# A change to a kernel

A Trainium2 kernel in raw Bass. Each change is traced through the code before it is run; then its result is given, and at the end why.

## The inputs

From the reference program:

~~~python
kernel_name = 'mk_xattn_ffn_d1_seqx_r4_0d4963'
~~~

The reference program's inputs, by name, type and shape:

~~~text
x: float32 [16, 128, 256]
ctx_1024: float32 [16, 128, 256]
L0_xattn_Wq_w: float32 [256, 256]
L0_xattn_Wq_b: float32 [256]
L0_xattn_Wk_w: float32 [256, 256]
L0_xattn_Wk_b: float32 [256]
L0_xattn_Wv_w: float32 [256, 256]
L0_xattn_Wv_b: float32 [256]
L0_xattn_Wo_w: float32 [256, 256]
L0_xattn_Wo_b: float32 [256]
L0_ffn_wqkv: float32 [2, 256, 1536]
L0_ffn_q_scale: float32 [2, 64]
L0_ffn_k_scale: float32 [2, 64]
L0_ffn_wo: float32 [2, 512, 256]
L0_ffn_ln_g: float32 [2, 256]
L0_ffn_ln_b: float32 [2, 256]
L0_ffn_w1: float32 [2, 256, 1364]
L0_ffn_b1: float32 [2, 1364]
L0_ffn_w2: float32 [2, 682, 256]
L0_ffn_b2: float32 [2, 256]
~~~

## The kernel

This version passes the check below. Parts that the changes do not touch are left out, as marked.

~~~python
import concourse.bass as bass
from concourse import mybir
from concourse.alu_op_type import AluOpType as ALU
from contextlib import ExitStack
import numpy as np
B, S, D = 16, 128, 256
P = 128
C2 = D // P
XH, XD = 16, 16
DEPTH, H, HD = 2, 8, 64
INNER = H * HD
C4 = INNER // P
HID = int(D * 4 * 2 / 3)
# ... lines 14 to 16 left out
PAIRS = B // 2
QPB = 4
QPP = 2 * QPB
WQKV = C2 * 3 * INNER
WATT = WQKV + C4 * D
W1N = C2 * NM * P
WFFN = W1N + (MFULL + 1) * D
GT = 4
GROUPS = B // GT
# ... lines 26 to 28 left out
class Step:
# ... lines 30 to 36 left out
    def times(self, k, plus=0):
        return k * self.c + plus if self.j is None else self.j * (2 * k) + (k * self.c + plus)
    def half(self, k, plus=0):
        return k * (self.c // 2) + plus if self.j is None else self.j * k + (k * (self.c // 2) + plus)
    def within(self, lo, hi):
        return self.j is not None or lo <= self.c < hi
class Signals:
    def __init__(self, sem):
# ... lines 45 to 65 left out
        self.ffn_w_made = sem("ffn_w_made")
        self.b1_product = sem("b1_product")
        self.b1_made = sem("b1_made")
# ... lines 69 to 74 stand in the diff
        self.rstd_ready = sem("rstd_ready")
        self.z_ready = sem("z_ready")
        self.zT_ready = sem("zT_ready")
# ... lines 78 to 84 left out
        self.V_ready = sem("V_ready")
# ... lines 86 to 90 left out
        self.QM_ready = sem("QM_ready")
# ... lines 92 to 100 left out
        self.xout_ready = sem("xout_ready")
# ... lines 102 to 119 left out
        self.q_ready = sem("q_ready")
        self.k_ready = sem("k_ready")
        self.v_ready = sem("v_ready")
# ... lines 123 to 126 left out
        self.qk_ab_ready = sem("qk_ab_ready")
# ... lines 128 to 130 left out
        self.v_lo_ready = sem("v_lo_ready")
# ... lines 132 to 141 left out
        self.max_ready = sem("max_ready")
        self.scores_ready = sem("scores_ready")
        self.exp_done = sem("exp_done")
        self.E_ready = sem("E_ready")
        self.p1_ready = sem("p1_ready")
        self.p2_ready = sem("p2_ready")
# ... lines 148 to 164 left out
        self.ffn_out_ready = sem("ffn_out_ready")
        self.y_ffn_ready = sem("y_ffn_ready")
        self.b2_added = sem("b2_added")
def wait(engine, semaphore, value):
    if not (isinstance(value, int) and value <= 0):
        engine.wait_ge(semaphore, value)
# ... lines 171 to 183 left out
def program(nc, x, ctx, wx, bx, bo, watt, scales, rot, wffn, lng, b1, b2, consts, out):
    fp32, f32r, bf16, fp16 = mybir.dt.float32, mybir.dt.float32r, mybir.dt.bfloat16, mybir.dt.float16
# ... lines 186 to 190 left out
    def sem(name):
        return held.enter_context(nc.semaphore(name))
    def f(ap):
        return ap.bitcast(fp32)
# ... lines 195 to 197 left out
    x_all = sb("x_all", [P, B, D])
    y_all = sb("y_all", [P, B, D])
    y_shift = sb("y_shift", [P, B, P])
    att_hi = sb("att_hi", [P, WATT], f32r)
    att_lo = sb("att_lo", [P, WATT], f32r)
# ... lines 203 to 205 left out
    rot_tab = sb("rot_tab", [P, 2, 2, HD])
    rot_scaled = sb("rot_scaled", [P, DEPTH, 2, 2, HD])
    bx_sb = sb("bx_sb", [P, 3, C2])
    bo_sb = sb("bo_sb", [P, D])
    b2_sb = sb("b2_sb", [P, DEPTH, D])
# ... lines 211 to 215 left out
    neg_half = sb("neg_half", [P, H * 2])
# ... lines 217 to 221 left out
    bn2 = sb("bn2", [P, 2, 6])
    mv2 = sb("mv2", [P, 2, 2])
    rstd2 = sb("rstd2", [P, 2])
# ... lines 225 to 236 stand in the diff
    QM_hi = [sx(f"QM_hi{i}", [P, C2, 2, 2, P], f32r) for i in range(2)]
    QM_lo = [sx(f"QM_lo{i}", [P, C2, 2, 2, P], f32r) for i in range(2)]
# ... lines 239 to 279 stand in the diff
        return sb(name, shape, dt, held_f)
    z4 = sf("z4", [P, GT, D])
    zf_hi, zf_lo = (sf(n, [P, C2, GT * P], f32r) for n in ("zf_hi", "zf_lo"))
# ... lines 283 to 286 left out
    bank = [held.enter_context(nc.psum_tensor(f"bank{i}", [P, 512], fp32)) for i in range(8)]
    g = Signals(sem)
    block = held.enter_context(nc.Block())
    def wx_part(t, n, c):
        return t[:, (n * C2 + c) * D:(n * C2 + c + 1) * D]
    def wqkv_part(t, c, n):
        return t[:, c * 3 * INNER + n * INNER:c * 3 * INNER + (n + 1) * INNER]
    def wo_part(t, c):
        return t[:, WQKV + c * D:WQKV + (c + 1) * D]
    def w1_part(t, c, m):
        return t[:, (c * NM + m) * P:(c * NM + m + 1) * P]
    def w2_part(t, m):
        return t[:, W1N + m * D:W1N + (m + 1) * D]
    wx_raw = y_all[:, 8:16, :].rearrange("p b d -> p (b d)")
    def hT(t, c):
        return t[:, c * (P + 1):c * (P + 1) + P]
# ... lines 303 to 308 left out
    FIRST = 1
    TILE0 = [l * B for l in range(DEPTH)]
    GRP0 = [l * GROUPS for l in range(DEPTH)]
    @block.sync
    def _(sp):
# ... lines 314 to 316 left out
        sp.dma_start(ctx_sb[0][:, :, :], ctx_dram[:, 0:2, :]).then_inc(g.ctx0_loaded, 16)
# ... lines 318 to 323 left out
        sp.dma_start(ctx_sb[1][:, :, :], ctx_dram[:, 2:4, :]).then_inc(g.ctx1_loaded, 16)
        sp.dma_start(stage[:, 0:WATT], watt[0]).then_inc(g.watt_loaded, 16)
        with sp.Fori(1, PAIRS // 2) as j:
            for slot in range(2):
                sp.wait_ge(g.cT_ready, j * 2 + (slot - 1))
                sp.dma_start(ctx_sb[slot][:, :, :], ctx_dram[:, bass.ds(j * 4 + 2 * slot, 2), :]
                             ).then_inc((g.ctx0_loaded, g.ctx1_loaded)[slot], 16)
        for l in range(DEPTH):
            sp.wait_ge(g.att_w_made, (l + 1) * PAIRS if l == 0 else PAIRS + GROUPS)
            sp.dma_start(stage[:, 0:WFFN], wffn[l]).then_inc(g.wffn_loaded, 16)
            with sp.Fori(0, B) as t:
                sp.wait_ge(g.y_att_ready, t + (TILE0[l] + 1))
                sp.dma_start(y_shift[1:P, bass.ds(t, 1), :], y_all[0:P - 1, bass.ds(t, 1), P:D]
# ... lines 337 to 341 left out
        with sp.Fori(0, GROUPS) as gr:
            sp.wait_ge(g.y_ffn_ready, gr * 2 + (2 * GRP0[DEPTH - 1] + 2 + FIRST))
# ... lines 344 to 347 left out
    def _(pe):
        def split_product(out_ap, l_hi, l_lo, r_hi, r_lo, first, last):
            nc.tensor.matmul(out_ap, l_hi, r_hi, start=first, stop=False)
            nc.tensor.matmul(out_ap, l_hi, r_lo, start=False, stop=False)
            return nc.tensor.matmul(out_ap, l_lo, r_hi, start=False, stop=last)
# ... lines 353 to 359 left out
        def project_z(h):
            pe.wait_ge(g.z_ready, h.times(1, 1))
            if h.j is None:
# ... lines 363 to 365 left out
            for b in range(2):
                for c in range(C2):
                    last = nc.tensor.transpose(v[:, c, b, :], z_sb[:, b, c * P:(c + 1) * P], ident)
# ... lines 369 to 372 left out
            for b in range(2):
                for c in range(C2):
                    last = nc.tensor.transpose(v[:, c, b, :], ctx_sb[h.slot][:, b, c * P:(c + 1) * P], ident)
            last.then_inc(g.cT_ready, 1)
        def project_qk(h, n, to, t_hi, t_lo):
            v = bank[to][:, :].rearrange("p (o n) -> p o n", o=C2)
            for o in range(C2):
                for c in range(C2):
                    last = split_product(
# ... lines 382 to 384 left out
        def project_q(h):
            if h.j is None and h.c == 0:
                pe.wait_ge(g.wx_lo_made, 4)
            pe.wait_ge(g.zT_lo_ready, h.times(1, 1))
            if h.j is None:
                wait(pe, g.q32_ready, h.c)
            wait(pe, g.xOT_lo_ready, h.times(1, -2))
            project_qk(h, 0, 2, zT_hi, zT_lo).then_inc(g.Q_ready, 1)
        def project_k(h):
            pe.wait_ge(g.cT_lo_ready, h.times(1, 1))
            pe.wait_ge(g.zT_lo_ready, h.times(1, 1))
            project_qk(h, 1, 0, cT_hi, cT_lo).then_inc(g.K_ready, 1)
        def project_v(h):
            pe.wait_ge(g.cT_lo_ready, h.times(1, 1))
            v = bank[1][:, :].rearrange("p (b n) -> p b n", b=2)
            for b in range(2):
                for c in range(C2):
                    last = split_product(v[:, b, :], cT_hi[:, c, b, :], cT_lo[:, c, b, :],
                                         wx_part(ffn_hi, 2, c), wx_part(ffn_lo, 2, c), c == 0, c == C2 - 1)
            last.then_inc(g.V_ready, 1)
# ... lines 405 to 415 left out
        def x_scores(p, q):
            b, r, n = q // QPB, q % QPB, q % 2
            if q == 0:
                pe.wait_ge(g.QM_ready, p.times(1, 1))
                pe.wait_ge(g.K_lo_ready, p.times(1, 1))
            pe.wait_ge(g.xmax_ready, p.times(QPP, q + 1))
            wait(pe, g.xE_ready, p.times(QPP, q - 1))
# ... lines 423 to 429 left out
        def x_weighted(p, q):
            b, r, n = q // QPB, q % QPB, q % 4
            if q == 0:
                pe.wait_ge(g.V_lo_ready, p.times(1, 1))
            if r == 0:
                wait(pe, g.xO_ready, p.times(2, b))
            pe.wait_ge(g.xp2_ready, p.times(QPP, q + 1))
            v = bank[7][:, 0:XH * (XD + 1)].rearrange("p (h n) -> p h n", h=XH)
            for c in range(C2):
                for e in range(2):
                    h, i = c * 8 + 2 * r + e, 2 * c + e
                    nc.tensor.matmul(v[:, h, :], x_p1[n][:, i, :], V_hi[p.slot][:, b, h, :], start=True, stop=False)
                    nc.tensor.matmul(v[:, h, :], x_p1[n][:, i, :], V_lo[p.slot][:, b, h, :], start=False, stop=False)
                    last = nc.tensor.matmul(v[:, h, :], x_p2[n][:, i, :], V_hi[p.slot][:, b, h, :], start=False, stop=True)
            last.then_inc(g.xPV_ready, 1)
        def x_transpose_o(t, h):
            pe.wait_ge(g.xO_ready, t.times(2, 2))
            if h is not None:
# ... lines 448 to 455 left out
        def x_output(t, h):
            pe.wait_ge(g.xOT_lo_ready, t.times(1, 1))
            if h is not None:
# ... lines 459 to 462 left out
            for b in range(2):
                for c in range(C2):
                    last = split_product(v[:, b, :], xOT_hi[:, c, b, :], xOT_lo[:, c, b, :],
                                         wx_part(ffn_hi, 3, c), wx_part(ffn_lo, 3, c), c == 0, c == C2 - 1)
            last.then_inc(g.xout_ready, 1)
# ... lines 468 to 470 left out
        def x_step(p):
            head, tail = p + 1, p + (-1)
            heads, tails = head.within(0, PAIRS), tail.within(0, PAIRS)
# ... lines 474 to 487 stand in the diff
                    if q == 0:
                        project_z(head)
# ... lines 490 to 495 left out
                if tails:
                    if q == 4:
# ... lines 498 to 503 stand in the diff
            if a.within(0, 1) and a.j is None:
                wait(pe, g.y_ffn_ready, t0 // B * 2 * GROUPS + FIRST)
                wait(pe, g.x_ready, PAIRS)
            if a.j is None:
                wait(pe, g.hT_lo_ready, t0 + a.c)
            wait(pe, g.y_att_ready, a.times(1, t0 - SKEW))
# ... lines 510 to 528 stand in the diff
            if h == 1:
                pe.wait_ge(g.qk_lo_ready, t.times(2, 2 * t0 + h))
            v = bank[3][:, :].rearrange("p (n j t) -> p n j t", n=2, j=2)
# ... lines 532 to 543 left out
            last = nc.tensor.matmul(bank[4][:, :], ident_bf[:, :], causal[:, :, :], start=False, stop=True,
                                    skip_group_check=True)
            last.then_inc(g.guess_ready, 1)
        def att_scores(t, t0, h):
            pe.wait_ge(g.qk_lo_ready, t.times(2, 2 * t0 + h + 1))
            pe.wait_ge(g.max_ready, t.times(2, 2 * t0 + h + 1))
            v = bank[5][:, :].rearrange("p (j e t) -> p j e t", j=2, e=2)
            kh, kl, qh, ql = (x[t.slot][h] for x in (k_hi, k_lo, qm_hi, qm_lo))
            for j in range(2):
                last = scores_less_max(v[:, j, :, :], kh[:, j, :], kl[:, j, :], qh[:, j, :, :], ql[:, j, :, :],
                                       nm[t.slot][h][:, 2 * j:2 * j + 2])
            last.then_inc(g.scores_ready, 1)
        def att_weighted(t, t0, h):
            if h == 0:
                pe.wait_ge(g.v_lo_ready, t.times(1, t0 + 1))
            pe.wait_ge(g.p2_ready, t.times(2, 2 * t0 + h + 1))
            wait(pe, g.O_ready, t.times(2, 2 * t0 + h))
            v = bank[6][:, 0:4 * (HD + 1)].rearrange("p (h n) -> p h n", h=4)
            for i in range(4):
                vh, vl = v_hi[t.slot][:, 4 * h + i, :], v_lo[t.slot][:, 4 * h + i, :]
                nc.tensor.matmul(v[:, i, :], p1[h][:, i, :], vh, start=True, stop=False)
                nc.tensor.matmul(v[:, i, :], p1[h][:, i, :], vl, start=False, stop=False)
                last = nc.tensor.matmul(v[:, i, :], p2[h][:, i, :], vh, start=False, stop=True)
            last.then_inc(g.PV_ready, 1)
# ... lines 568 to 576 left out
        def att_output(t, t0):
            pe.wait_ge(g.OT_lo_ready, t.times(1, t0 + 1))
            for c in range(C4):
                last = split_product(bank[7][:, 0:D], OT_hi[:, c, :], OT_lo[:, c, :],
                                     wo_part(att_hi, c), wo_part(att_lo, c), c == 0, c == C4 - 1)
            last.then_inc(g.att_out_ready, 1)
        def att_step(t0):
            def body(i):
                a, b, c, d = i + 2, i + 1, i, i + (-1)
# ... lines 586 to 608 stand in the diff
                    att_guess(b, t0, 0)
                    att_transpose_qk(b, t0, 1)
                if on(a + 1):
# ... lines 612 to 630 left out
        def ffn_up(gr, m):
# ... lines 632 to 636 left out
            for k in range(2 if m < MFULL else 1):
                for c in range(C2):
                    w = [w1_part(t, c, 2 * m + k) for t in (ffn_hi, ffn_lo)]
                    last = split_product(bank[a + k][:, :], w[0], w[1], zf_hi[:, c, :], zf_lo[:, c, :], c == 0, c == C2 - 1)
            last.then_inc(g.h_ready, 1)
        def ffn_down(gr):
            wait(pe, g.y_ffn_ready, gr * 2 + FIRST)
            for i in range(2):
                for t in range(2):
                    for m in range(MFULL + 1):
# ... lines 647 to 650 left out
                        last = split_product(bank[6 + i][:, t * D:(t + 1) * D], u_hi[rows, m, cols], u_lo[rows, m, cols],
                                             w2_part(ffn_hi, m)[rows, :], w2_part(ffn_lo, m)[rows, :], m == 0, m == MFULL)
                last.then_inc(g.ffn_out_ready, 1)
        for l in range(DEPTH):
            t0, g0 = TILE0[l], GRP0[l]
# ... lines 656 to 674 left out
    def _(act):
# ... lines 676 to 678 left out
        for n in range(4):
            cols = slice(n * 2 * D, (n + 1) * 2 * D)
            copy(ffn_hi[:, cols], wx_raw[:, cols]).then_inc(g.wx_hi_made, 1)
        act.wait_ge(g.vectors_loaded, 7 * 16)
        def x_exp(p, q):
            n = q % 4
            act.wait_ge(g.xscores_ready, p.times(QPP, q + 1))
            wait(act, g.xp2_ready, p.times(QPP, q - 3))
            nc.scalar.activation(x_E[n].rearrange("p i t -> p (i t)"), bank[5 + q % 2][:, :], ACT.Exp,
                                 scale=float(XD) ** -0.5).then_inc(g.xE_ready, 1)
            act.wait_ge(g.xE_ready, p.times(QPP, q + 1))
            wait(act, g.xPV_ready, p.times(QPP, q - 3))
            copy(x_p1[n][:, :, :], x_E[n]).then_inc(g.xp1_ready, 1)
        def x_step(p):
            head, tail = p + 1, p + (-1)
            heads, tails, here = head.within(0, PAIRS), tail.within(0, PAIRS), p.within(0, PAIRS)
            for q in range(QPP):
                if heads and q == 1:
                    act.wait_ge(g.zT_ready, head.times(1, 1))
                    wait(act, g.Q_ready, head.times(1))
                    copy(zT_hi[:, :, :, :].rearrange("p c b t -> p (c b t)"), bank[0][:, :]).then_inc(g.zT_hi_ready, 1)
                    act.wait_ge(g.cT_ready, head.times(1, 1))
                    wait(act, g.V_ready, head.times(1))
                    copy(cT_hi[:, :, :, :].rearrange("p c b t -> p (c b t)"), bank[1][:, :]).then_inc(g.cT_hi_ready, 1)
                if heads and q in (3, 4):
# ... lines 704 to 709 left out
                    for c in range(C2):
                        last = nc.scalar.activation((q32, k32)[n][:, c, :, :].rearrange("p b t -> p (b t)"),
                                                    bank[(2, 0)[n]][:, c * D:(c + 1) * D], ACT.Identity,
                                                    bias=bx_sb[:, n, c:c + 1])
                    last.then_inc((g.q32_ready, g.k32_ready)[n], 1)
                if tails and q == 5:
                    act.wait_ge(g.xOT_ready, tail.times(1, 1))
                    wait(act, g.xout_ready, tail.times(1))
                    for c in range(C2):
                        last = nc.scalar.activation(xOT_hi[:, c, :, :].rearrange("p b t -> p (b t)"),
                                                    bank[2][:, c * D:(c + 1) * D], ACT.Identity, bias=bx_sb[:, 2, c:c + 1])
                    last.then_inc(g.xOT_hi_ready, 1)
                if heads and q == 6:
                    act.wait_ge(g.V_ready, head.times(1, 1))
                    wait(act, g.xPV_ready, head.times(QPP, -QPP))
                    copy(V_hi[head.slot][:, :, :, 0:XD].rearrange("p b h n -> p (b h) n"),
                         bank[1][:, :].rearrange("p (h n) -> p h n", n=XD)).then_inc(g.V_hi_ready, 1)
                if here:
                    x_exp(p, q)
        run_steps(act, x_step, -1, PAIRS, 2, PAIRS - 3)
# ... lines 730 to 732 left out
        def att_hT(a, t0):
            act.wait_ge(g.yT_ready, a.times(1, t0 + 1))
            wait(act, g.v_ready, a.times(1, t0 - 1))
            copy(hT_out(hT_hi[a.slot]), bank[7][:, 0:D].rearrange("p (c t) -> p c t", c=C2)).then_inc(g.hT_hi_ready, 1)
        def att_squares(a, t0, n):
            act.wait_ge((g.q_ready, g.k_ready)[n], a.times(1, t0 + 1))
            wait(act, g.sums_done, a.times(2, 2 * t0 + n - 1))
            nc.scalar.activation(squares[:, n, :], bank[n][:, :], ACT.Square).then_inc(g.squares_ready, 1)
        def att_v(a, t0):
            act.wait_ge(g.v_ready, a.times(1, t0 + 1))
            wait(act, g.PV_ready, a.times(2, 2 * t0 - 2))
            copy(v_hi[a.slot][:, :, 0:HD], bank[2][:, :].rearrange("p (h n) -> p h n", h=H)).then_inc(g.v_hi_ready, 1)
        def att_qk_hi(t, t0, h):
# ... lines 746 to 748 left out
            for e in range(2):
                rows = slice(64 * e, 64 * e + 64)
                copy(qm_hi[t.slot][h][rows, :, e, :], v[rows, 0, :, :])
            copy(k_hi[t.slot][h][:, :, :], v[:, 1, :, :]).then_inc(g.qk_hi_ready, 1)
        def att_qk_bf(t, t0, h):
            wait(act, g.guess_ready, t.times(2, 2 * t0 + h))
            act.wait_ge(g.qk_hi_ready, t.times(2, 2 * t0 + h + 1))
            copy(qm_bf[:, :, :, :], f(qm_hi[t.slot][h][:, :, :, :]))
            copy(k_bf[:, :, :], f(k_hi[t.slot][h][:, :, :])).then_inc(g.qk_bf_ready, 1)
        def att_exp(t, t0, h):
            act.wait_ge(g.scores_ready, t.times(2, 2 * t0 + h + 1))
            wait(act, g.p2_ready, t.times(2, 2 * t0 + h - 1))
            nc.scalar.activation(E[h][:, :, :].rearrange("p i t -> p (i t)"), bank[5][:, :], ACT.Exp).then_inc(g.exp_done, 1)
# ... lines 762 to 765 left out
        def att_oT(t, t0):
            act.wait_ge(g.OT_ready, t.times(1, t0 + 1))
            wait(act, g.att_out_ready, t.times(1, t0))
            copy(OT_hi[:, :, :].rearrange("p c t -> p (c t)"), bank[7][:, :]).then_inc(g.OT_hi_ready, 1)
        def att_step(t0):
            def body(i):
                a, b, c, d = i + 2, i + 1, i, i + (-1)
                on = lambda t: t.within(0, B)
                if on(c):
# ... lines 775 to 785 stand in the diff
                if on(d):
# ... lines 787 to 798 stand in the diff
                    y_copy(a + 2, t0)
            return body
        def ffn_hT(gr):
# ... lines 802 to 816 left out
        def ffn_u_hi(gr, m):
            act.wait_ge(g.u_ready, gr * (MFULL + 1) + (m + 1))
            if m == 0:
                wait(act, g.ffn_out_ready, gr * 2 + FIRST)
            rows = slice(0, P if m < MFULL else 64)
            copy(u_hi[rows, m, :], u32[m % 2][rows, :]).then_inc(g.u_hi_ready, 1)
        def ffn_group(gr, l):
            for m in range(MFULL + 1):
                ffn_gelu(gr, m, l)
                if m > 0:
                    ffn_u_hi(gr, m - 1)
# ... lines 828 to 834 stand in the diff
            act.wait_ge(g.y_att_ready, t0 + B)
            act.wait_ge(g.b1_made, l + 1)
# ... lines 837 to 842 left out
    def _(dve):
# ... lines 844 to 849 left out
        for i in range(2):
            nc.vector.memset(V_hi[i][:, :, :, XD:XD + 1], 1.0).then_inc((g.y_ffn_ready, g.ffn_out_ready)[i], FIRST)
# ... lines 852 to 855 left out
        def ln_stats(h):
            if h.j is None and h.c < 2:
# ... lines 858 to 866 left out
        def ln_apply(h):
            dve.wait_ge(g.rstd_ready, h.times(1, 1))
            wait(dve, g.zT_ready, h.times(1))
            for b in range(2):
                last = nc.vector.tensor_scalar(z_sb[:, b, :], x_all[:, bass.ds(h.times(2, b), 1), :].squeeze(1),
# ... lines 872 to 879 left out
        def x_max(p, q):
            n = q % 2
            dve.wait_ge(g.xguess_ready, p.times(QPP, q + 1))
            wait(dve, g.xscores_ready, p.times(QPP, q - 1))
            nc.vector.tensor_reduce(x_nm[n][:, :], bank[3 + n][:, :].rearrange("p (i t) -> p i t", i=4), AX.X,
                                    ALU.max, negate=True).then_inc(g.xmax_ready, 1)
        def x_p2_part(p, q):
            n = q % 4
            dve.wait_ge(g.xp1_ready, p.times(QPP, q + 1))
            wait(dve, g.xPV_ready, p.times(QPP, q - 3))
            sub(x_p2[n][:, :, :], x_E[n], x_p1[n][:, :, :]).then_inc(g.xp2_ready, 1)
        def x_normalise(p, b):
            dve.wait_ge(g.xPV_ready, p.times(QPP, QPB * (b + 1)))
            v = bank[7][:, 0:XH * (XD + 1)].rearrange("p (h n) -> p h n", h=XH)
            wait(dve, g.xO_ready, p.times(2, b))
            nc.vector.reciprocal(x_rinv[:, :], v[:, :, XD:XD + 1].squeeze(2)).then_inc(g.xrinv_ready, 1)
            dve.wait_ge(g.xrinv_ready, p.times(2, b + 1))
            wait(dve, g.xOT_ready, p.times(1))
            nc.vector.tensor_tensor(x_O[:, b, :].rearrange("p (h n) -> p h n", h=XH), v[:, :, 0:XD],
                                    broadcast(x_rinv[:, :].unsqueeze(2), [P, XH, XD]), ALU.mult).then_inc(g.xO_ready, 1)
        def x_oT_low(t):
            dve.wait_ge(g.xOT_hi_ready, t.times(1, 1))
            wait(dve, g.xout_ready, t.times(1))
            for c in range(C2):
                last = nc.vector.scalar_tensor_tensor(
                    xOT_lo[:, c, :, :].rearrange("p b t -> p (b t)"), bank[2][:, c * D:(c + 1) * D], bx_sb[:, 2, c:c + 1],
                    f(xOT_hi[:, c, :, :]).rearrange("p b t -> p (b t)"), ALU.add, ALU.subtract)
            last.then_inc(g.xOT_lo_ready, 1)
        def x_residual(t):
            dve.wait_ge(g.xout_ready, t.times(1, 1))
# ... lines 910 to 931 left out
        for n in range(4):
            dve.wait_ge(g.wx_hi_made, n + 1)
            cols = slice(n * 2 * D, (n + 1) * 2 * D)
# ... lines 935 to 939 left out
        def x_step(p):
            head, tail = p + 1, p + (-1)
            heads, tails, here = head.within(0, PAIRS), tail.within(0, PAIRS), p.within(0, PAIRS)
            for q in range(QPP):
                if q < QPP - 1 and here:
                    x_max(p, q + 1)
                if q == QPP - 1 and heads:
                    x_max(head, 0)
                if q == 0 and tails:
                    x_p2_part(tail, QPP - 1)
                if q > 0 and here:
                    x_p2_part(p, q - 1)
# ... lines 952 to 958 stand in the diff
                if heads and q in (3, 4):
                    n = q - 3
                    dve.wait_ge((g.q32_ready, g.k32_ready)[n], head.times(1, 1))
                    wait(dve, g.xscores_ready, head.times(QPP, -QPP))
                    src, dst = (q32, k32)[n], (Q_hi, K_hi)[n][head.slot]
# ... lines 964 to 969 stand in the diff
                    ln_apply(head + 1)
                if heads and q == 6:
                    dve.wait_ge(g.V_hi_ready, head.times(1, 1))
                    wait(dve, g.xPV_ready, head.times(QPP, -QPP))
# ... lines 974 to 981 stand in the diff
        def att_hT(a, t0):
            dve.wait_ge(g.hT_hi_ready, a.times(1, t0 + 1))
            wait(dve, g.v_ready, a.times(1, t0 - 1))
            sub(hT_out(hT_lo[a.slot]), bank[7][:, 0:D].rearrange("p (c t) -> p c t", c=C2),
                f(hT_out(hT_hi[a.slot]))).then_inc(g.hT_lo_ready, 1)
        def att_rotate(a, t0, l, n):
            wait(dve, g.qk_sum, a.times(2, 2 * t0 + n - 1))
            v = bank[n][:, :].rearrange("p (h u d) -> p h u d", h=H, u=2)
            tab = rot_scaled[:, l, n, :, :].rearrange("p f (u d) -> p f u d", u=2)
            nc.vector.tensor_tensor(qk_a[:, n, :].rearrange("p (h d) -> p h d", h=H),
                                    bank[n][:, :].rearrange("p (h d) -> p h d", h=H),
                                    broadcast(rot_scaled[:, l, n, 0, :].unsqueeze(1), [P, H, HD]), ALU.mult)
            last = nc.vector.tensor_tensor(qk_b[:, n, :].rearrange("p (h u d) -> p h u d", h=H, u=2), v[:, :, ::-1, :],
                                           broadcast(tab[:, 1, :, :].unsqueeze(1), [P, H, 2, HD // 2]), ALU.mult)
            last.then_inc(g.qk_ab_ready, 1)
        def att_sums(a, t0, n):
            dve.wait_ge(g.squares_ready, a.times(2, 2 * t0 + n + 1))
            wait(dve, g.rnorm_ready, a.times(2, 2 * t0 + n - 1))
            nc.vector.tensor_reduce(ss[:, n, :], squares[:, n, :].rearrange("p (h d) -> p h d", h=H), AX.X,
                                    ALU.add).then_inc(g.sums_done, 1)
        def att_v(a, t0):
            dve.wait_ge(g.v_hi_ready, a.times(1, t0 + 1))
            sub(v_lo[a.slot][:, :, 0:HD], bank[2][:, :].rearrange("p (h n) -> p h n", h=H),
                v_hi[a.slot][:, :, 0:HD]).then_inc(g.v_lo_ready, 1)
        def att_qk_lo(t, t0, h):
            dve.wait_ge(g.qk_hi_ready, t.times(2, 2 * t0 + h + 1))
            v = bank[3][:, :].rearrange("p (n j t) -> p n j t", n=2, j=2)
            for e in range(2):
                rows = slice(64 * e, 64 * e + 64)
                sub(qm_lo[t.slot][h][rows, :, e, :], v[rows, 0, :, :], f(qm_hi[t.slot][h][rows, :, e, :]))
            sub(k_lo[t.slot][h][:, :, :], v[:, 1, :, :], f(k_hi[t.slot][h][:, :, :])).then_inc(g.qk_lo_ready, 1)
# ... lines 1013 to 1016 left out
        def att_p2(t, t0, h):
            dve.wait_ge(g.p1_ready, t.times(2, 2 * t0 + h + 1))
            sub(p2[h][:, :, :], E[h][:, :, :], p1[h][:, :, :]).then_inc(g.p2_ready, 1)
        def att_normalise(t, t0, h):
            dve.wait_ge(g.PV_ready, t.times(2, 2 * t0 + h + 1))
            v = bank[6][:, 0:4 * (HD + 1)].rearrange("p (h n) -> p h n", h=4)
            nc.vector.reciprocal(rinv[:, h, :], v[:, :, HD:HD + 1].squeeze(2)).then_inc(g.rinv_ready, 1)
            dve.wait_ge(g.rinv_ready, t.times(2, 2 * t0 + h + 1))
            wait(dve, g.OT_ready, t.times(1, t0))
            nc.vector.tensor_tensor(O[:, 4 * h * HD:4 * (h + 1) * HD].rearrange("p (h n) -> p h n", h=4), v[:, :, 0:HD],
                                    broadcast(rinv[:, h, :].unsqueeze(2), [P, 4, HD]), ALU.mult).then_inc(g.O_ready, 1)
        def att_oT(t, t0):
            dve.wait_ge(g.OT_hi_ready, t.times(1, t0 + 1))
            wait(dve, g.att_out_ready, t.times(1, t0))
            sub(OT_lo[:, :, :].rearrange("p c t -> p (c t)"), bank[7][:, :],
                f(OT_hi[:, :, :]).rearrange("p c t -> p (c t)")).then_inc(g.OT_lo_ready, 1)
        def att_residual(t, t0):
            dve.wait_ge(g.att_out_ready, t.times(1, t0 + 1))
            y = y_all[:, bass.ds(t.times(1), 1), :].squeeze(1)
            nc.vector.tensor_tensor(y, bank[7][:, 0:D], y, ALU.add).then_inc(g.y_att_ready, 1)
        def att_step(t0, l):
            def body(i):
                a, b, c, d = i + 2, i + 1, i, i + (-1)
# ... lines 1040 to 1069 stand in the diff
        def ffn_stats(gr, n, l):
            dve.wait_ge(g.y_shifted, gr * (16 * GT) + 16 * GT)
            wait_apart(dve, g.fz_ready, gr, g.wait_carried)
            for t in range(GT):
                nc.vector.bn_stats(bn[:, t, 0, :], y_all[:, bass.ds(n * GT + t, 1), 0:P].squeeze(1))
                last = nc.vector.bn_stats(bn[:, t, 1, :], y_shift[:, bass.ds(n * GT + t, 1), :].squeeze(1))
# ... lines 1076 to 1080 left out
        def ffn_normalise(gr, n):
            dve.wait_ge(g.frstd_ready, gr + 1)
            wait(dve, g.fzT_ready, gr * 2)
            for t in range(GT):
                nc.vector.tensor_scalar(z4[:, t, 0:P], y_all[:, bass.ds(n * GT + t, 1), 0:P].squeeze(1),
                                        mv[:, t, 0:1], rstd[:, t:t + 1], ALU.subtract, ALU.mult)
                last = nc.vector.tensor_scalar(z4[:, t, P:D], y_shift[:, bass.ds(n * GT + t, 1), :].squeeze(1),
# ... lines 1088 to 1102 left out
        def ffn_u_lo(gr, m):
            dve.wait_ge(g.u_hi_ready, gr * (MFULL + 1) + (m + 1))
            if m == 0:
                wait(dve, g.ffn_out_ready, gr * 2 + FIRST)
            rows = slice(0, P if m < MFULL else 64)
            sub(u_lo[rows, m, :], u32[m % 2][rows, :], f(u_hi[rows, m, :])).then_inc(g.u_lo_ready, 1)
        def ffn_residual(gr, n):
            dve.wait_ge(g.b2_added, gr + 1)
            for i in range(2):
                dve.wait_ge(g.ffn_out_ready, gr * 2 + (i + 1 + FIRST))
# ... lines 1113 to 1119 left out
                    ffn_u_lo(gr, m - 1)
            ffn_u_lo(gr, MFULL)
        for l in range(DEPTH):
# ... lines 1123 to 1142 stand in the diff
            step = att_step(t0, l)
            step(Step(-SKEW))
            step(Step(-2))
# ... lines 1146 to 1166 left out
    def _(pool):
# ... lines 1168 to 1189 left out
        def x_step(p):
            head, tail = p + 1, p + (-1)
            heads, tails, here = head.within(0, PAIRS), tail.within(0, PAIRS), p.within(0, PAIRS)
            if (p + (-2)).within(0, PAIRS):
                ln_power(p + (-2), rstd2[:, 0:2], mv2[:, :, 1:2].squeeze(2), g.var2_ready, g.eps2_added, g.rstd2_ready)
            if here:
                pool.wait_ge(g.z_ready, p.times(1, 1))
                pair = tiles_of(x_all, p.times(2), 2)
                nc.gpsimd.tensor_tensor(pair, pair, broadcast(bo_sb[:, :].unsqueeze(1), [P, 2, D]), ALU.add).then_inc(g.bo_added, 1)
            if (head + 1).within(1, PAIRS):
                ln_power(head + 1, rstd[:, 0:2], mv[:, 0:2, 1:2].squeeze(2), g.var_ready, g.eps_added, g.rstd_ready)
            if heads:
                n = head.slot
                pool.wait_ge(g.Q_hi_ready, head.times(1, 1))
                nc.gpsimd.tensor_tensor(q_lo[:, :, :, :], q32[:, :, :, :], f(Q_hi[n][:, :, :, :]), ALU.subtract).then_inc(g.q_lo_ready, 1)
# ... lines 1205 to 1209 left out
                nc.gpsimd.tensor_tensor(K_lo[n][:, :, :, :], k32[:, :, :, :], f(K_hi[n][:, :, :, :]), ALU.subtract).then_inc(g.K_lo_ready, 1)
                wait_apart(pool, g.q_lo_ready, head.times(1, 1), g.wait_carried)
                masked(QM_lo[n], q_lo[:, :, :, :], 0)
# ... lines 1213 to 1218 stand in the diff
        def att_rnorm(a, t0, n):
            wait_apart(pool, g.sums_done, a.times(2, 2 * t0 + n + 1), g.wait_carried)
            nc.gpsimd.tensor_scalar(ss[:, n, :], ss[:, n, :], NORM_FLOOR2, 1.0, ALU.max, ALU.mult).then_inc(g.ss_ready, 1)
            pool.wait_ge(g.ss_ready, a.times(2, 2 * t0 + n + 1))
            wait(pool, g.qk_ready, a.times(2, 2 * t0 + n - 1))
            nc.gpsimd.tensor_tensor(rnorm[:, n, :], ss[:, n, :], neg_half[:, 0:H], ALU.pow).then_inc(g.rnorm_ready, 1)
        def att_qk_sum(a, t0, n):
            pool.wait_ge(g.qk_ab_ready, a.times(2, 2 * t0 + n + 1))
            wait(pool, g.qkT_ready, a.times(2, 2 * t0 - 2))
            nc.gpsimd.tensor_tensor(qk[a.slot][:, n, :], qk_a[:, n, :], qk_b[:, n, :], ALU.add).then_inc(g.qk_sum, 1)
        def att_qk_scale(a, t0, n):
            pool.wait_ge(g.qk_sum, a.times(2, 2 * t0 + n + 1))
            pool.wait_ge(g.rnorm_ready, a.times(2, 2 * t0 + n + 1))
            v = qk[a.slot][:, n, :].rearrange("p (h d) -> p h d", h=H)
            nc.gpsimd.tensor_tensor(v, v, broadcast(rnorm[:, n, :].unsqueeze(2), [P, H, HD]), ALU.mult).then_inc(g.qk_ready, 1)
        def att_mask(t, t0, h):
            wait_apart(pool, g.exp_done, t.times(2, 2 * t0 + h + 1), g.wait_carried)
            nc.gpsimd.affine_select(out=E[h][:, :, :], in_=E[h][:, :, :], compare_op=ALU.is_ge, fill=0.0, base=0,
                                    pattern=[[0, 4], [1, P]], channel_multiplier=-1).then_inc(g.E_ready, 1)
        def att_step(t0):
            def body(i):
                a, c, d = i + 2, i, i + (-1)
# ... lines 1241 to 1259 stand in the diff
            nc.gpsimd.tensor_scalar(rstd[:, :], mv[:, :, 1:2].squeeze(2), LN_EPS, 1.0, ALU.add, ALU.mult).then_inc(g.feps_added, 1)
            pool.wait_ge(g.feps_added, gr + 1)
            nc.gpsimd.tensor_tensor(rstd[:, :], rstd[:, :], neg_half[:, 0:GT], ALU.pow).then_inc(g.frstd_ready, 1)
        def ffn_bias(gr, n, l):
            pool.wait_ge(g.fz_ready, gr + 1)
            y = tiles_of(y_all, n * GT, GT)
            last = nc.gpsimd.tensor_tensor(y, y, broadcast(b2_sb[:, l, :].unsqueeze(1), [P, GT, D]), ALU.add)
# ... lines 1267 to 1271 left out
        for l in range(DEPTH):
            t0, g0 = TILE0[l], GRP0[l]
# ... lines 1274 to 1279 left out
            with pool.Fori(0, GROUPS - 1) as j:
                ffn_power(j + (g0 + 1))
                ffn_bias(j + g0, j, l)
                if l + 1 < DEPTH:
# ... lines 1284 to 1286 left out
                    split_weights(att_hi, att_lo, j * n, n, g.att_w_hi, g.att_w_made, j + (PAIRS + 1))
            ffn_bias(g0 + GROUPS - 1, GROUPS - 1, l)
            if l + 1 < DEPTH:
                split_weights(att_hi, att_lo, (GROUPS - 1) * n, n, g.att_w_hi, g.att_w_made, PAIRS + GROUPS)
    held.close()
def constants():
    half = np.arange(0, HD, 2, dtype=np.float32)
    inv_freq = (1.0 / 10000.0 ** (half / HD)).astype(np.float32)
    t = np.arange(S, dtype=np.float32)
    freqs = np.concatenate([t[:, None] * inv_freq[None, :]] * 2, axis=-1).astype(np.float32)
    base = (half + np.float32(0.4 * HD)) / np.float32(1.4 * HD)
# ... lines 1298 to 1300 left out
    sign = np.concatenate([-np.ones(HD // 2), np.ones(HD // 2)]).astype(np.float32)
# ... lines 1302 to 1309 left out
def kernel(**inputs):
# ... lines 1311 to 1331 left out
    def padded(w):
        out = np.zeros(((MFULL + 1) * P, D), w.dtype)
        out[:HID] = w
        return out
    wffn = np.stack([np.concatenate([rows_to_partitions(chunked(a["L0_ffn_w1"][l]).reshape(D, NM * P)),
# ... lines 1337 to 1339 left out
    scales = np.stack([np.stack([a[n], np.roll(a[n], HD // 2, axis=1)], 1) for n in ("L0_ffn_q_scale", "L0_ffn_k_scale")], 1)
# ... lines 1341 to 1348 left out
    args.append(nc.dram_tensor("out_0", (B, S, D), mybir.dt.float32, kind="ExternalOutput").ap())
# ... lines 1350 to 1352 left out
~~~

## The check

Each version is built for the chip and then run in the instruction-level simulator with its race detector on. The run must end, and the outputs must be finite and agree with the reference within bounds. A version can fail by a data race, a semaphore race, a deadlock, NaN or inf, wrong values, a read of memory that it has not written, or a refusal by the build. The simulator fills memory that was never written with NaN and refuses most reads of bytes that still belong to an earlier tile.

## Change 1, to the kernel above

~~~diff
--- before.py
+++ after.py
@@ -69,6 +69,8 @@
         self.w1_scaled = sem("w1_scaled")
         self.zeros_a = sem("zeros_a")
         self.zeros_made = sem("zeros_made")
+        self.qm_zeros_made = sem("qm_zeros_made")
+        self.shift_zero = sem("shift_zero")
         self.bn_done = sem("bn_done")
         self.var_ready = sem("var_ready")
         self.eps_added = sem("eps_added")
@@ -225,12 +227,6 @@
     held_x = ExitStack()
     def sx(name, shape, dt=fp32):
         return sb(name, shape, dt, held_x)
-    ctx_sb = [sx(f"ctx_sb{i}", [P, 2, D]) for i in range(2)]
-    z_sb = sx("z_sb", [P, 2, D])
-    zT_hi, zT_lo = (sx(n, [P, C2, 2, P], f32r) for n in ("zT_hi", "zT_lo"))
-    cT_hi, cT_lo = (sx(n, [P, C2, 2, P], f32r) for n in ("cT_hi", "cT_lo"))
-    q32, k32 = sx("q32", [P, C2, 2, P]), sx("k32", [P, C2, 2, P])
-    q_lo = sx("q_lo", [P, C2, 2, P])
     Q_hi = [sx(f"Q_hi{i}", [P, C2, 2, P], f32r) for i in range(2)]
     K_hi = [sx(f"K_hi{i}", [P, C2, 2, P], f32r) for i in range(2)]
     K_lo = [sx(f"K_lo{i}", [P, C2, 2, P], f32r) for i in range(2)]
@@ -239,41 +235,47 @@
     KM_hi = [sx(f"KM_hi{i}", [P, C2, 2, 2, P], f32r) for i in range(2)]
     V_hi = [sx(f"V_hi{i}", [P, 2, XH, XD + 1], fp16) for i in range(2)]
     V_lo = [sx(f"V_lo{i}", [P, 2, XH, XD + 1], fp16) for i in range(2)]
+    xOT_hi, xOT_lo = (sx(n, [P, C2, 2, P], f32r) for n in ("xOT_hi", "xOT_lo"))
     x_nm = [sx(f"x_nm{i}", [P, 4], bf16) for i in range(2)]
     x_E = [y_shift[:, 4 * i:4 * i + 4, :] for i in range(4)]
     x_p1 = [sx(f"x_p1{i}", [P, 4, P], fp16) for i in range(4)]
-    x_p2 = [sx(f"x_p2{i}", [P, 4, P], fp16) for i in range(4)]
     x_rinv = sx("x_rinv", [P, XH])
     x_O = sx("x_O", [P, 2, D])
-    xOT_hi, xOT_lo = (sx(n, [P, C2, 2, P], f32r) for n in ("xOT_hi", "xOT_lo"))
+    ctx_sb = [sx(f"ctx_sb{i}", [P, 2, D]) for i in range(2)]
+    z_sb = sx("z_sb", [P, 2, D])
+    zT_hi, zT_lo = (sx(n, [P, C2, 2, P], f32r) for n in ("zT_hi", "zT_lo"))
+    cT_hi, cT_lo = (sx(n, [P, C2, 2, P], f32r) for n in ("cT_hi", "cT_lo"))
+    q32, k32 = sx("q32", [P, C2, 2, P]), sx("k32", [P, C2, 2, P])
+    q_lo = sx("q_lo", [P, C2, 2, P])
+    x_p2 = [sx(f"x_p2{i}", [P, 4, P], fp16) for i in range(4)]
     held_x.close()
     held_a = ExitStack()
     def sa(name, shape, dt=fp32):
         return sb(name, shape, dt, held_a)
     y_tile = [sa(f"y_tile{i}", [P, D]) for i in range(2)]
-    hT_hi = [sa(f"hT_hi{i}", [P, 2 * (P + 2)], f32r) for i in range(2)]
-    hT_lo = [sa(f"hT_lo{i}", [P, 2 * (P + 2)], f32r) for i in range(2)]
     squares = sa("squares", [P, 2, INNER])
     ss = sa("ss", [P, 2, H])
     rnorm = sa("rnorm", [P, 2, H])
     qk_a = sa("qk_a", [P, 2, INNER])
     qk_b = sa("qk_b", [P, 2, INNER])
     qk = [sa(f"qk{i}", [P, 2, INNER]) for i in range(2)]
-    qm_hi = [[sa(f"qm_hi{i}{h}", [P, 2, 2, P], f32r) for h in range(2)] for i in range(2)]
-    qm_lo = [[sa(f"qm_lo{i}{h}", [P, 2, 2, P], f32r) for h in range(2)] for i in range(2)]
     k_hi = [[sa(f"k_hi{i}{h}", [P, 2, P], f32r) for h in range(2)] for i in range(2)]
     k_lo = [[sa(f"k_lo{i}{h}", [P, 2, P], f32r) for h in range(2)] for i in range(2)]
     qm_bf = sa("qm_bf", [P, 2, 2, P], bf16)
     k_bf = sa("k_bf", [P, 2, P], bf16)
     nm = [[sa(f"nm{i}{h}", [P, 4], bf16) for h in range(2)] for i in range(2)]
-    v_hi = [sa(f"v_hi{i}", [P, H, HD + 1], fp16) for i in range(2)]
-    v_lo = [sa(f"v_lo{i}", [P, H, HD + 1], fp16) for i in range(2)]
     E = [sa(f"E{h}", [P, 4, P]) for h in range(2)]
     p1 = [sa(f"p1{h}", [P, 4, P], fp16) for h in range(2)]
     p2 = [sa(f"p2{h}", [P, 4, P], fp16) for h in range(2)]
     rinv = sa("rinv", [P, 2, 4])
     O = sa("O", [P, INNER])
     OT_hi, OT_lo = (sa(n, [P, C4, P], f32r) for n in ("OT_hi", "OT_lo"))
+    v_hi = [sa(f"v_hi{i}", [P, H, HD + 1], fp16) for i in range(2)]
+    v_lo = [sa(f"v_lo{i}", [P, H, HD + 1], fp16) for i in range(2)]
+    hT_hi = [sa(f"hT_hi{i}", [P, 2 * (P + 2)], f32r) for i in range(2)]
+    hT_lo = [sa(f"hT_lo{i}", [P, 2 * (P + 2)], f32r) for i in range(2)]
+    qm_hi = [[sa(f"qm_hi{i}{h}", [P, 2, 2, P], f32r) for h in range(2)] for i in range(2)]
+    qm_lo = [[sa(f"qm_lo{i}{h}", [P, 2, 2, P], f32r) for h in range(2)] for i in range(2)]
     held_a.close()
     held_f = ExitStack()
     def sf(name, shape, dt=fp32):
@@ -474,14 +476,14 @@
             here = p.within(0, PAIRS)
             hh = head if heads else None
             for q in range(QPP):
+                if q < 2 and tails:
+                    x_weighted(tail, QPP - 2 + q)
+                if q in (3, 4, 5, 7) and here:
+                    x_weighted(p, q - 2)
                 if q < QPP - 1 and here:
                     x_guess(p, q + 1)
                 if q == QPP - 1 and heads:
                     x_guess(head, 0)
-                if q < 2 and tails:
-                    x_weighted(tail, QPP - 2 + q)
-                if q >= 2 and here:
-                    x_weighted(p, q - 2)
                 if here:
                     x_scores(p, q)
                 if heads:
@@ -498,6 +500,8 @@
                         x_transpose_o(tail, hh)
                     if q == 6:
                         x_output(tail, hh)
+                if q in (2, 6) and here:
+                    x_weighted(p, q - 2)
         run_steps(pe, x_step, -1, PAIRS, 2, PAIRS - 3)
         def att_transpose_y(a, t0):
             pe.wait_ge(g.y_tile_ready, a.times(1, t0 + 1))
@@ -510,19 +514,21 @@
             for c in range(C2):
                 last = nc.tensor.transpose(bank[7][:, c * P:(c + 1) * P], y_tile[a.slot][:, c * P:(c + 1) * P], ident)
             last.then_inc(g.yT_ready, 1)
-        def att_qkv(a, t0, n):
+        def project(a, n):
+            for c in range(C2):
+                last = split_product(bank[n][:, :], hT(hT_hi[a.slot], c), hT(hT_lo[a.slot], c),
+                                     wqkv_part(att_hi, c, n), wqkv_part(att_lo, c, n), c == 0, c == C2 - 1)
+            return last
+        def att_qk(a, t0, n):
             if n == 0:
                 pe.wait_ge(g.hT_lo_ready, a.times(1, t0 + 1))
                 if a.j is None and a.c == 0:
                     pe.wait_ge(g.att_w_made, PAIRS if t0 == 0 else PAIRS + GROUPS)
-            if n < 2:
-                wait(pe, g.qk_ab_ready, a.times(2, 2 * t0 + n - 1))
-            else:
-                wait(pe, g.v_lo_ready, a.times(1, t0))
-            for c in range(C2):
-                last = split_product(bank[n][:, :], hT(hT_hi[a.slot], c), hT(hT_lo[a.slot], c),
-                                     wqkv_part(att_hi, c, n), wqkv_part(att_lo, c, n), c == 0, c == C2 - 1)
-            last.then_inc((g.q_ready, g.k_ready, g.v_ready)[n], 1)
+            wait(pe, g.qk_ab_ready, a.times(2, 2 * t0 + n - 1))
+            project(a, n).then_inc((g.q_ready, g.k_ready)[n], 1)
+        def att_v(b, t0):
+            wait(pe, g.v_lo_ready, b.times(1, t0))
+            project(b, 2).then_inc(g.v_ready, 1)
         def att_transpose_qk(t, t0, h):
             if h == 0:
                 pe.wait_ge(g.qk_ready, t.times(2, 2 * t0 + 2))
@@ -586,23 +592,23 @@
                 on = lambda t: t.within(0, B)
                 if on(c):
                     att_scores(c, t0, 0)
-                if on(a):
-                    att_qkv(a, t0, 0)
+                if on(d):
+                    att_weighted(d, t0, 1)
+                if on(b):
+                    att_v(b, t0)
                 if on(c):
                     att_guess(c, t0, 1)
                 if on(a):
-                    att_qkv(a, t0, 1)
+                    att_qk(a, t0, 0)
+                    att_qk(a, t0, 1)
                 if on(c):
-                    att_weighted(c, t0, 0)
                     att_scores(c, t0, 1)
                 if on(d):
                     att_transpose_o(d, t0)
                 if on(b):
                     att_transpose_qk(b, t0, 0)
-                if on(a):
-                    att_qkv(a, t0, 2)
                 if on(c):
-                    att_weighted(c, t0, 1)
+                    att_weighted(c, t0, 0)
                 if on(d):
                     att_output(d, t0)
                 if on(b):
@@ -775,11 +781,12 @@
                     att_qk_hi(c, t0, 1)
                     att_qk_bf(c, t0, 1)
                     att_exp(c, t0, 0)
-                if on(a):
-                    att_squares(a, t0, 0)
+                if on(b):
+                    att_v(b, t0)
                 if on(c):
                     att_p1(c, t0, 0)
                 if on(a):
+                    att_squares(a, t0, 0)
                     att_squares(a, t0, 1)
                 if on(c):
                     att_exp(c, t0, 1)
@@ -787,12 +794,9 @@
                     att_oT(d, t0)
                 if on(b):
                     att_qk_hi(b, t0, 0)
+                    att_qk_bf(b, t0, 0)
                 if on(c):
                     att_p1(c, t0, 1)
-                if on(b):
-                    att_qk_bf(b, t0, 0)
-                if on(a):
-                    att_v(a, t0)
                 if on(a + 1):
                     att_hT(a + 1, t0)
                 if on(a + 2):
@@ -828,7 +832,9 @@
             ffn_u_hi(gr, MFULL)
         for l in range(DEPTH):
             t0, g0 = TILE0[l], GRP0[l]
-            act.wait_ge(g.zeros_made, l + 1)
+            if l == 0:
+                act.wait_ge(g.zeros_made, 1)
+                act.wait_ge(g.qm_zeros_made, 1)
             act.wait_ge(*((g.y_ready, PAIRS) if l == 0 else (g.y_ffn_ready, 2 * GRP0[l] + FIRST)))
             y_copy(Step(0), t0)
             run_steps(act, att_step(t0), -SKEW, B, 2, B - 5)
@@ -952,7 +958,7 @@
                 if heads and q == 1:
                     x_low(head, zT_lo, zT_hi, bank[0][:, :], g.zT_hi_ready, g.zT_lo_ready, g.Q_ready)
                     x_low(head, cT_lo, cT_hi, bank[1][:, :], g.cT_hi_ready, g.cT_lo_ready, g.V_ready)
-                if tails and q == 2:
+                if tails and q == 1:
                     x_normalise(tail, 1)
                 if (p + (-2)).within(0, PAIRS) and q == 2:
                     y_first(p + (-2))
@@ -964,6 +970,8 @@
                     copy(flat(dst), flat(src)).then_inc((g.Q_hi_ready, g.K_hi_ready)[n], 1)
                 if (head + 1).within(1, PAIRS) and q == 2:
                     ln_stats(head + 1)
+                if here and q == 5:
+                    x_normalise(p, 0)
                 if tails and q == 5:
                     x_oT_low(tail)
                 if (head + 1).within(1, PAIRS) and q == 5:
@@ -974,8 +982,6 @@
                     sub(V_lo[head.slot][:, :, :, 0:XD].rearrange("p b h n -> p (b h) n"),
                         bank[1][:, :].rearrange("p (h n) -> p h n", n=XD),
                         V_hi[head.slot][:, :, :, 0:XD].rearrange("p b h n -> p (b h) n")).then_inc(g.V_lo_ready, 1)
-                if here and q == 6:
-                    x_normalise(p, 0)
                 if tails and q == 7:
                     x_residual(tail)
         run_steps(dve, x_step, -1, PAIRS + 1, 2, PAIRS - 3)
@@ -1040,30 +1046,31 @@
                 on = lambda t: t.within(0, B)
                 if on(c):
                     att_qk_lo(c, t0, 1)
+                if on(d):
+                    att_normalise(d, t0, 1)
+                if on(b):
+                    att_v(b, t0)
+                if on(c):
                     att_max(c, t0, 1)
+                    att_p2(c, t0, 0)
                 if on(a):
                     att_sums(a, t0, 0)
                     att_rotate(a, t0, l, 0)
-                if on(c):
-                    att_p2(c, t0, 0)
+                    att_sums(a, t0, 1)
+                if on(d):
+                    att_oT(d, t0)
+                if on(b):
+                    att_qk_lo(b, t0, 0)
                 if on(a):
-                    att_sums(a, t0, 1)
                     att_rotate(a, t0, l, 1)
                 if on(c):
                     att_normalise(c, t0, 0)
                 if on(d):
-                    att_oT(d, t0)
-                if on(b):
-                    att_qk_lo(b, t0, 0)
-                if on(c):
-                    att_p2(c, t0, 1)
-                    att_normalise(c, t0, 1)
-                if on(a):
-                    att_v(a, t0)
-                if on(d):
                     att_residual(d, t0)
                 if on(b):
                     att_max(b, t0, 0)
+                if on(c):
+                    att_p2(c, t0, 1)
                 if on(a + 1):
                     att_hT(a + 1, t0)
             return body
@@ -1123,20 +1130,16 @@
             t0, g0 = TILE0[l], GRP0[l]
             if l > 0:
                 dve.wait_ge(g.y_ffn_ready, 2 * GRP0[l] + FIRST)
-                dve.wait_ge(g.ffn_out_ready, 2 * GRP0[l] + FIRST)
-            for i in range(2):
-                for t in (hT_hi, hT_lo):
-                    nc.vector.memset(f(t[i][:, P + 1:P + 2]), 0.0)
-                for h in range(2):
-                    for t in (qm_hi, qm_lo):
-                        nc.vector.memset(f(t[i][h][64:P, :, 0, :]), 0.0)
-                        nc.vector.memset(f(t[i][h][0:64, :, 1, :]), 0.0)
-                nc.vector.memset(v_hi[i][:, :, HD:HD + 1], 1.0)
-                last = nc.vector.memset(v_lo[i][:, :, HD:HD + 1], 0.0)
-            if l == 0:
-                last = nc.vector.memset(y_shift[0:1, :, :], 0.0)
-            last.then_inc(g.zeros_made, 1)
-            dve.wait_ge(g.zeros_made, l + 1)
+            else:
+                dve.wait_ge(g.xout_ready, PAIRS)
+                for i in range(2):
+                    for t in (hT_hi, hT_lo):
+                        nc.vector.memset(f(t[i][:, P + 1:P + 2]), 0.0)
+                    nc.vector.memset(v_hi[i][:, :, HD:HD + 1], 1.0)
+                    last = nc.vector.memset(v_lo[i][:, :, HD:HD + 1], 0.0)
+                last.then_inc(g.zeros_made, 1)
+                nc.vector.memset(y_shift[0:1, :, :], 0.0).then_inc(g.shift_zero, 1)
+                dve.wait_ge(g.shift_zero, 1)
             if l == 0:
                 dve.wait_ge(g.y_ready, PAIRS)
                 dve.wait_ge(g.rot_scaled_made, 1)
@@ -1213,6 +1216,14 @@
                 masked(QM_lo[n], q_lo[:, :, :, :], 1).then_inc(g.QM_ready, 1)
             if here:
                 split_weights(att_hi, att_lo, p.times(WATT // PAIRS), WATT // PAIRS, g.att_w_hi, g.att_w_made, p.times(1, 1))
+            if p.j is None and p.c == PAIRS - 1:
+                pool.wait_ge(g.V_ready, PAIRS)
+                pool.wait_ge(g.QM_ready, PAIRS)
+                for t in (qm_hi, qm_lo):
+                    for i in range(2):
+                        for h in range(2):
+                            last = nc.gpsimd.memset(f(t[i][h][:, :, :, :]), 0.0)
+                last.then_inc(g.qm_zeros_made, 1)
         x_step(Step(-1))
         pool.wait_ge(g.watt_loaded, 16)
         run_steps(pool, x_step, 0, PAIRS + 1, 2, PAIRS - 3)
@@ -1241,19 +1252,19 @@
                 on = lambda t: t.within(0, B)
                 if on(c):
                     att_mask(c, t0, 0)
+                if on(a):
+                    att_rnorm(a, t0, 0)
+                    att_qk_sum(a, t0, 0)
+                    att_rnorm(a, t0, 1)
+                    att_qk_scale(a, t0, 0)
+                if on(c):
+                    att_mask(c, t0, 1)
+                if on(a):
+                    att_qk_sum(a, t0, 1)
+                    att_qk_scale(a, t0, 1)
                 if on(d):
                     n = WFFN // B
                     split_weights(ffn_hi, ffn_lo, d.times(n), n, g.ffn_w_hi, g.ffn_w_made, d.times(1, t0 + 1))
-                if on(a):
-                    att_rnorm(a, t0, 0)
-                    att_qk_sum(a, t0, 0)
-                if on(c):
-                    att_mask(c, t0, 1)
-                if on(a):
-                    att_rnorm(a, t0, 1)
-                    att_qk_scale(a, t0, 0)
-                    att_qk_sum(a, t0, 1)
-                    att_qk_scale(a, t0, 1)
             return body
         def ffn_power(gr):
             wait_apart(pool, g.fvar_ready, gr + 1, g.wait_carried)
~~~

### Trace

1. Diff in order.
- Signals: adds `qm_zeros_made`, `shift_zero`.
- SBUF lists: moves `ctx_sb` through `q_lo`, `x_p2` to the end of held_x; moves `v_hi/v_lo`, `hT_*`, `qm_*` to the end of held_a. Sizes unchanged.
- PE `x_step`: `x_weighted` moves before `x_guess`, and to the step's end for q 2 and 6 (bank 7).
- PE: `att_qkv` splits into `att_qk(a)` (banks 0, 1) and `att_v(b)` (bank 2), one step later.
- PE `att_step`: `att_weighted(d,1)` goes a step later; `att_weighted(c,0)` goes after `att_scores(c,1)`.
- ACT: `att_v(b)` early, squares together, `att_qk_bf(b,0)` earlier; zeros wait only at l == 0.
- DVE `x_step`: `x_normalise` at q 1 and q 5.
- DVE `att_step` reordered; memsets only at l == 0 after `xout_ready`.
- Pool: memsets whole `qm` at p = 7; `att_step` reordered.

2. Overlay, bytes per partition from the common base. In held_x: Q_hi/K_hi/K_lo to 12288, QM and KM to 36864, V to 41216, xOT to 45312, x_nm to 45328, x_p1 to 49424, x_rinv and x_O to 51536, ctx_sb to 55632, z_sb to 57680, zT to 61776, cT to 65872, q32/k32 to 69968, q_lo to 72016, x_p2 after. In held_a: k_lo ends at 30848, OT at 46784, v at 50944, hT at 55104, qm_hi at 63296, qm_lo at 71488. So qm lies over ctx_sb[1]'s end, z_sb, zT, cT, q32, k32 and most of q_lo; x_p2 begins above it. Small alignment padding leaves the same picture.

3. Does the Pool memset run too early? `pool.wait_ge(g.V_ready, PAIRS)` follows PE's last `project_v`. MATMULs complete in program order, so earlier z, ctx and cT readers are done; whether `project_q`/`project_k` precede it is in left-out lines, but ACT consumes Q, K, V at q 3, 4, 6. `QM_ready` 8 comes after Pool's own q_lo and k32 reads, themselves behind DVE's Q_hi copy; the K_hi wait is left out. V_ready 8 arises in PE step 6, so Pool does not stall for ever. Writers of qm wait: ACT on `qm_zeros_made`, DVE through `qk_hi_ready`.

4. DVE memsets cover v and hT, over x_p1, x_rinv, x_O and ctx_sb. `dve.wait_ge(g.xout_ready, PAIRS)` places them after pair 7's weighted products and transposes. y_shift row 0 overlays x_E, whose ACT and DVE users precede the same products. Do the constants survive to layer 1? FFN buffers restart at the base: z4, zf_hi and zf_lo total 12288; lines 283 to 286 are left out, so the end against 46784 cannot be formed. The removed DVE `ffn_out_ready` wait is subsumed by DVE's own residual wait; ACT keeps `y_ffn_ready`.

5. Cross-attention order. DVE q = 5 `x_normalise(p,0)` needs xPV 8p+4, from PE's `x_weighted(p,3)` opening q = 5; that needs xp2 8p+4, from DVE q = 4. `x_weighted(p,4)`, end of PE q = 6, needs xO 2p+1: met. `x_weighted(tail,7)` at PE q = 1 needs DVE's q = 0 part, and then `x_normalise(tail,1)` at DVE q = 1 follows. `x_weighted(p,0)`, end of q = 2, needs xO 2p: met. At p = -1 only heads run and at p = 8 only tails. No cycle, and bank 7 is always handed over by xO_ready.

6. `att_v(b)` reads hT[b.slot]; the next writer of that slot is tile T = b+2 with `wait(act, g.v_ready, a.times(1, t0 - 1))`, which is v_ready ≥ T-1, tile b included. ACT `att_v(b)` overwrites v_hi of tile b-2 = d; its wait PV ≥ 2b-2 = 2(d+1) covers `att_weighted(d,1)`. Banks 0 and 1: each rotate follows its sums, hence its squares, so ACT and DVE do not read one bank together and qk_ab releases it. Bank 6: `O_ready` 2c guards `att_weighted(c,0)`. These close.

7. Bank 5 is written by `att_scores` and read by `att_exp`. `att_scores` waits only on `qk_lo_ready` and `max_ready`; neither is an exp signal. What orders `att_exp(d,1)` before `att_scores(c,0)`? qk_lo(c,0) needs ACT's qk_hi(c,0), which in the previous step stands after `att_exp(…,1)` on ACT, a strict FIFO per the Trainium skill's TensorE page. Ordered on every tile.

8. What orders `att_exp(c,0)` before `att_scores(c,1)`? Formerly PE ran `att_weighted(c,0)` directly before it, whose `p2_ready` 2c+1 wait implies p1, E and exp(c,0). That call now follows `att_scores(c,1)`. Middle trip, c = 7: scores(7,1) needs max 16; DVE runs `att_v(b)` before `att_max(c,1)`; it waits `v_hi_ready`, from ACT `att_v(8)`, queued after `att_exp(7,0)`. Ordered, by way of tile b.

9. Last trip, i = 15: c = 15, d = 14, b = 16, a = 17. `on(b)` and `on(a)` are false. PE: scores(15,0), weighted(14,1), guess(15,1), scores(15,1). DVE: qk_lo(15,1), normalise(14,1), max(15,1). ACT: qk_hi(15,1), qk_bf(15,1), exp(15,0). At t0 = 0 scores(15,1) waits qk_lo 32 and max 32. qk_lo 32 comes from qk_hi(15,1), ahead of exp(15,0) on ACT. max 32 comes from the guess, whose bf16 inputs come from qk_bf(15,1), also ahead of exp. normalise(14,1) hangs on tile 14's p2. None passes through exp(15,0).

10. Could left-out lines close it? Parts of `att_guess` and `att_max` are hidden (532 to 543, 1013 to 1016), so an exp wait there cannot be excluded. `att_scores` is shown whole apart from the helper `scores_less_max`, which is handed only access patterns. On the printed lines PE may write bank 5 while ACT reads scores(15,0) from it. The PSUM page makes two engines in one bank and quadrant a collision, with no arbitration.

11. Deadlock in the remaining orders, middle trip: PE att_v(b) → ACT att_v(b) → DVE att_v(b), max(c,1) → PE scores(c,1) → ACT exp(c,1) → Pool mask(c,1) → ACT p1(c,1) → DVE p2(c,1). Pool's earlier rnorm(a,0), qk_sum(a,0) and rnorm(a,1) need DVE sums and rotate(a,0), which precede `att_oT(d)`. qk_bf(b,0) needs guess(c,1), already issued on PE. No cycle.

12. Weighing: space is neutral and the zeroing is guarded as far as printed, with the FFN extent unseen. The first fault expected is in layer 0's last tile: `att_scores(15,1)` overwrites bank 5 with nothing ordering it after `att_exp(15,0)`. The ordering is missing on every schedule, whatever the timing, so the race detector should report it before any value comparison. Forecast: a data race on PSUM.

Verdict before the run: it fails with a data race (chance of passing: 17 in 100).

### Result

The version failed with a data race.

~~~text
PsumBankConflict: PSUM bank conflict (core 0): PE WRITE(bank5) and the earlier Activation READ(bank5) both use PSUM bank 5, partitions 0-31, and nothing orders them: the earlier instruction is Activation instruction #519 and engine PE is only synchronized with Activation instructions through #518.
Prior Instruction I-5673 : ACT Activation wait:S[p2_ready]>=29 out=[dt.float32@E0_set:[[512, 128], [1, 512]]] in=[dt.float32@bank5_set:[[512, 128], [1, 512]], 0, 1, 0] func=ActivationFunctionType.Exp  update:S[exp_done]++1
Current Instruction I-2981 :  PE Matmult wait:S[max_ready]>=32 out=[dt.float32@bank5_set:[[512, 128], [1, 256]]] in=[dt.float32r@qm_hi11_set:[[512, 128], [1, 256]], dt.float32r@k_hi11_set:[[256, 128], [1, 128]]] start_tensor_calc=True stop_tensor_calc=False tile_size=(128, 128) tile_position=(0, 0) 
~~~

## Trying a fix

Steps 9 and 10 found this fault: `max_ready` >= 32 marks `att_scores(15,1)` on PE, `p2_ready` >= 29 marks `att_exp(15,0)`, ACT #519, and both use bank 5. A repair must order each `att_scores` after the preceding exp; its own entry serves every trip.

~~~diff
--- before.py
+++ after.py
@@ -552,4 +552,5 @@
             last.then_inc(g.guess_ready, 1)
         def att_scores(t, t0, h):
+            wait(pe, g.exp_done, t.times(2, 2 * t0 + h))
             pe.wait_ge(g.qk_lo_ready, t.times(2, 2 * t0 + h + 1))
             pe.wait_ge(g.max_ready, t.times(2, 2 * t0 + h + 1))
~~~

`exp_done` reaches 2(t0 + t) + h exactly when the exp before this score product has finished, so bank 5 is free on every trip. That exp needs only scores already issued and `p2_ready` of the previous tile, so no cycle appears. The next increment follows the PE wait. The remaining risk is what the first failure hid: the FFN buffers, whose extent is left out, against the once-written constants, and layer 1. Chance of passing: 82 in 100.

The patched version passed the check.

The pass confirms the added wait; the patched version was not run on a chip. It cures the race. At h = 0 and on tiles before the last, the printed lines already gave this order. The forecast's "needs only" leaves out ACT's queue: `att_qk_bf(c,1)`, ahead of `att_exp(c,0)`, waits for `guess_ready` too, which PE had already issued.

## Why change 1 failed

In the passing kernel `att_weighted(c, t0, 0)` stood just before `att_scores(c, t0, 1)`. Its wait on `p2_ready` implied that the first half's Exp had read bank 5.

The deciding rule, in the message and the PSUM page of the Trainium skill, is that two engines using one bank and quadrant must be ordered. The page says that the hardware neither arbitrates nor stalls, so an overlap on a chip returns an error and wrong reads.

The trace in hindsight. Step 9 decided it, and step 8 supplied both halves: the lost guard and the substitute through `att_v(b)`.

One label in step 9 is false: i = 15 is the last trip for tile c, not the last trip, because d = 15 still needs i = 16. Its conclusion does not depend on the label.

Step 10 rested on left-out parts of `att_guess` and `att_max`; the message shows that they give PE no order after that Exp. Steps 3 and 4 left open the hidden K_hi wait and the extent of the FFN buffers. The patched version passes with one added wait, so the check finds no fault in the moved buffers, the zeroing done once, or the reordering that step 11 checked for a cycle.

To carry over. When a software-pipelined step is reordered, list the waits that a moved call had supplied to the calls after it. Then test the last trips, where the `on(...)` guards remove the later tiles whose chains were ordering a PSUM bank by accident.
